# First full version of the DLRM tower: embedding gathers, bilinear pair interaction with split-precision matmuls, and a three-layer MLP on hand-placed semaphores

A Trainium2 kernel in raw Bass, reviewed for correctness before it was run.

## The reference

~~~python
import numpy as np
import jax
import jax.numpy as jnp
def _softmax(x, axis=-1):
    return jax.nn.softmax(x, axis=axis)
def _gelu(x):
    return jax.nn.gelu(x, approximate=True)
def _silu(x):
    return jax.nn.silu(x)
def _sigmoid(x):
    return jax.nn.sigmoid(x)
def _layernorm(x, axis=-1, eps=1e-05):
    m = jnp.mean(x, axis=axis, keepdims=True)
    v = jnp.var(x, axis=axis, keepdims=True)
    return (x - m) / jnp.sqrt(v + eps)
def _scatter_add(tgt, idx, src, axis=0):
    return tgt.at[idx].add(src)
def _segment_sum(src, seg, n):
    return jax.ops.segment_sum(src, seg, n)
kernel_name = 'mk_dlrm_tower_d1_rec_r8_09a21f'
def setup_inputs(seed: int=0):
    np.random.seed(seed)
    _w = jnp.asarray
    def _rec_inputs():
        import jax
        import jax.numpy as jnp
        _tk = jax.random.key(seed)
        dense_ctx = jax.random.normal(jax.random.fold_in(_tk, 190), (1024, 16), jnp.float32)
        ids = jnp.stack([jax.random.randint(jax.random.fold_in(_tk, 200 + f), (1024,), 0, v, jnp.int32) for f, v in enumerate([1000, 1000, 12500, 1250, 125000, 125000, 1000, 1250, 125000, 1000, 12500, 12500, 1000, 1250, 1250, 1250, 12500, 12500, 1250, 1000, 1250, 12500, 12500, 1000, 1250, 1250, 12500, 1000, 1000, 1000, 1000, 1000])], axis=1)
        tbl_0 = 0.05 * jax.random.normal(jax.random.fold_in(_tk, 500 + 0), (1000, 64), jnp.float32)
        tbl_1 = 0.05 * jax.random.normal(jax.random.fold_in(_tk, 500 + 1), (1000, 64), jnp.float32)
        tbl_2 = 0.05 * jax.random.normal(jax.random.fold_in(_tk, 500 + 2), (12500, 64), jnp.float32)
        tbl_3 = 0.05 * jax.random.normal(jax.random.fold_in(_tk, 500 + 3), (1250, 64), jnp.float32)
        tbl_4 = 0.05 * jax.random.normal(jax.random.fold_in(_tk, 500 + 4), (125000, 64), jnp.float32)
        tbl_5 = 0.05 * jax.random.normal(jax.random.fold_in(_tk, 500 + 5), (125000, 64), jnp.float32)
        tbl_6 = 0.05 * jax.random.normal(jax.random.fold_in(_tk, 500 + 6), (1000, 64), jnp.float32)
        tbl_7 = 0.05 * jax.random.normal(jax.random.fold_in(_tk, 500 + 7), (1250, 64), jnp.float32)
        tbl_8 = 0.05 * jax.random.normal(jax.random.fold_in(_tk, 500 + 8), (125000, 64), jnp.float32)
        tbl_9 = 0.05 * jax.random.normal(jax.random.fold_in(_tk, 500 + 9), (1000, 64), jnp.float32)
        tbl_10 = 0.05 * jax.random.normal(jax.random.fold_in(_tk, 500 + 10), (12500, 64), jnp.float32)
        tbl_11 = 0.05 * jax.random.normal(jax.random.fold_in(_tk, 500 + 11), (12500, 64), jnp.float32)
        tbl_12 = 0.05 * jax.random.normal(jax.random.fold_in(_tk, 500 + 12), (1000, 64), jnp.float32)
        tbl_13 = 0.05 * jax.random.normal(jax.random.fold_in(_tk, 500 + 13), (1250, 64), jnp.float32)
        tbl_14 = 0.05 * jax.random.normal(jax.random.fold_in(_tk, 500 + 14), (1250, 64), jnp.float32)
        tbl_15 = 0.05 * jax.random.normal(jax.random.fold_in(_tk, 500 + 15), (1250, 64), jnp.float32)
        tbl_16 = 0.05 * jax.random.normal(jax.random.fold_in(_tk, 500 + 16), (12500, 64), jnp.float32)
        tbl_17 = 0.05 * jax.random.normal(jax.random.fold_in(_tk, 500 + 17), (12500, 64), jnp.float32)
        tbl_18 = 0.05 * jax.random.normal(jax.random.fold_in(_tk, 500 + 18), (1250, 64), jnp.float32)
        tbl_19 = 0.05 * jax.random.normal(jax.random.fold_in(_tk, 500 + 19), (1000, 64), jnp.float32)
        tbl_20 = 0.05 * jax.random.normal(jax.random.fold_in(_tk, 500 + 20), (1250, 64), jnp.float32)
        tbl_21 = 0.05 * jax.random.normal(jax.random.fold_in(_tk, 500 + 21), (12500, 64), jnp.float32)
        tbl_22 = 0.05 * jax.random.normal(jax.random.fold_in(_tk, 500 + 22), (12500, 64), jnp.float32)
        tbl_23 = 0.05 * jax.random.normal(jax.random.fold_in(_tk, 500 + 23), (1000, 64), jnp.float32)
        tbl_24 = 0.05 * jax.random.normal(jax.random.fold_in(_tk, 500 + 24), (1250, 64), jnp.float32)
        tbl_25 = 0.05 * jax.random.normal(jax.random.fold_in(_tk, 500 + 25), (1250, 64), jnp.float32)
        tbl_26 = 0.05 * jax.random.normal(jax.random.fold_in(_tk, 500 + 26), (12500, 64), jnp.float32)
        tbl_27 = 0.05 * jax.random.normal(jax.random.fold_in(_tk, 500 + 27), (1000, 64), jnp.float32)
        tbl_28 = 0.05 * jax.random.normal(jax.random.fold_in(_tk, 500 + 28), (1000, 64), jnp.float32)
        tbl_29 = 0.05 * jax.random.normal(jax.random.fold_in(_tk, 500 + 29), (1000, 64), jnp.float32)
        tbl_30 = 0.05 * jax.random.normal(jax.random.fold_in(_tk, 500 + 30), (1000, 64), jnp.float32)
        tbl_31 = 0.05 * jax.random.normal(jax.random.fold_in(_tk, 500 + 31), (1000, 64), jnp.float32)
        _rk = jax.random.fold_in(_tk, 7)
        W_top1 = 0.0441942 * jax.random.normal(jax.random.fold_in(_tk, 801), (512, 512), jnp.float32)
        W_top2 = 0.0441942 * jax.random.normal(jax.random.fold_in(_tk, 802), (512, 256), jnp.float32)
        W_top3 = 0.0625 * jax.random.normal(jax.random.fold_in(_tk, 803), (256, 1), jnp.float32)
        b_top1 = jnp.zeros((512,), jnp.float32)
        b_top2 = jnp.zeros((256,), jnp.float32)
        return (dense_ctx, ids, tbl_0, tbl_1, tbl_2, tbl_3, tbl_4, tbl_5, tbl_6, tbl_7, tbl_8, tbl_9, tbl_10, tbl_11, tbl_12, tbl_13, tbl_14, tbl_15, tbl_16, tbl_17, tbl_18, tbl_19, tbl_20, tbl_21, tbl_22, tbl_23, tbl_24, tbl_25, tbl_26, tbl_27, tbl_28, tbl_29, tbl_30, tbl_31, W_top1, b_top1, W_top2, b_top2, W_top3)
    dense_ctx, ids, tbl_0, tbl_1, tbl_2, tbl_3, tbl_4, tbl_5, tbl_6, tbl_7, tbl_8, tbl_9, tbl_10, tbl_11, tbl_12, tbl_13, tbl_14, tbl_15, tbl_16, tbl_17, tbl_18, tbl_19, tbl_20, tbl_21, tbl_22, tbl_23, tbl_24, tbl_25, tbl_26, tbl_27, tbl_28, tbl_29, tbl_30, tbl_31, W_top1, b_top1, W_top2, b_top2, W_top3 = _rec_inputs()
    def _L0_rec_setup():
        import jax, jax.numpy as jnp
        import numpy as np
        key = jax.random.key(seed)
        k1, k2 = jax.random.split(key)
        B, F, D = (512, 32, 64)
        P = F * (F - 1) // 2
        x = jax.random.normal(k1, (B, F, D), dtype=jnp.float32)
        W = jax.random.normal(k2, (P, D, D), dtype=jnp.float32) * (1.0 / np.sqrt(D))
        return {'x': x, 'W': W}
    _L0_rec_all = _L0_rec_setup()
    _L0_rec_in = {k: v for k, v in _L0_rec_all.items() if k in ('W',)}
    del _L0_rec_all
    return {'dense_ctx': dense_ctx, 'ids': ids, 'tbl_0': tbl_0, 'tbl_1': tbl_1, 'tbl_2': tbl_2, 'tbl_3': tbl_3, 'tbl_4': tbl_4, 'tbl_5': tbl_5, 'tbl_6': tbl_6, 'tbl_7': tbl_7, 'tbl_8': tbl_8, 'tbl_9': tbl_9, 'tbl_10': tbl_10, 'tbl_11': tbl_11, 'tbl_12': tbl_12, 'tbl_13': tbl_13, 'tbl_14': tbl_14, 'tbl_15': tbl_15, 'tbl_16': tbl_16, 'tbl_17': tbl_17, 'tbl_18': tbl_18, 'tbl_19': tbl_19, 'tbl_20': tbl_20, 'tbl_21': tbl_21, 'tbl_22': tbl_22, 'tbl_23': tbl_23, 'tbl_24': tbl_24, 'tbl_25': tbl_25, 'tbl_26': tbl_26, 'tbl_27': tbl_27, 'tbl_28': tbl_28, 'tbl_29': tbl_29, 'tbl_30': tbl_30, 'tbl_31': tbl_31, 'W_top1': W_top1, 'b_top1': b_top1, 'W_top2': W_top2, 'b_top2': b_top2, 'W_top3': W_top3, 'L0_rec_W': _L0_rec_in['W']}
def reference(dense_ctx, ids, tbl_0, tbl_1, tbl_2, tbl_3, tbl_4, tbl_5, tbl_6, tbl_7, tbl_8, tbl_9, tbl_10, tbl_11, tbl_12, tbl_13, tbl_14, tbl_15, tbl_16, tbl_17, tbl_18, tbl_19, tbl_20, tbl_21, tbl_22, tbl_23, tbl_24, tbl_25, tbl_26, tbl_27, tbl_28, tbl_29, tbl_30, tbl_31, W_top1, b_top1, W_top2, b_top2, W_top3, L0_rec_W):
    import jax
    import jax.numpy as jnp
    def _L0_rec_ref(x, W):
        import jax, jax.numpy as jnp
        import numpy as np
        F = x.shape[1]
        idx_i, idx_j = np.triu_indices(F, k=1)
        xi = x[:, idx_i, :]
        xj = x[:, idx_j, :]
        left = jnp.einsum('bpd,pde->bpe', xi, W)
        out = jnp.sum(left * xj, axis=-1)
        return out
    e = jnp.stack([tbl_0[ids[:, 0]], tbl_1[ids[:, 1]], tbl_2[ids[:, 2]], tbl_3[ids[:, 3]], tbl_4[ids[:, 4]], tbl_5[ids[:, 5]], tbl_6[ids[:, 6]], tbl_7[ids[:, 7]], tbl_8[ids[:, 8]], tbl_9[ids[:, 9]], tbl_10[ids[:, 10]], tbl_11[ids[:, 11]], tbl_12[ids[:, 12]], tbl_13[ids[:, 13]], tbl_14[ids[:, 14]], tbl_15[ids[:, 15]], tbl_16[ids[:, 16]], tbl_17[ids[:, 17]], tbl_18[ids[:, 18]], tbl_19[ids[:, 19]], tbl_20[ids[:, 20]], tbl_21[ids[:, 21]], tbl_22[ids[:, 22]], tbl_23[ids[:, 23]], tbl_24[ids[:, 24]], tbl_25[ids[:, 25]], tbl_26[ids[:, 26]], tbl_27[ids[:, 27]], tbl_28[ids[:, 28]], tbl_29[ids[:, 29]], tbl_30[ids[:, 30]], tbl_31[ids[:, 31]]], axis=1)
    z = _L0_rec_ref(e, L0_rec_W)
    z = z.reshape(z.shape[0], -1)
    h = jnp.concatenate([z, dense_ctx], axis=1)
    h = jnp.maximum(h @ W_top1 + b_top1, 0.0)
    h = jnp.maximum(h @ W_top2 + b_top2, 0.0)
    y = h @ W_top3
    return y
_drawn_inputs = setup_inputs
def setup_inputs(seed=0):
    import zlib
    import numpy as np
    out = dict(_drawn_inputs(seed))
    spreads = {'b_top1': (0.0, 0.1), 'b_top2': (0.0, 0.1)}
    factors = {}
    for name, (base, spread) in spreads.items():
        noise = np.random.default_rng([zlib.crc32(name.encode()), seed]).standard_normal(out[name].shape)
        drawn = base * np.exp(spread * noise) if base else spread * noise
        out[name] = jnp.asarray(drawn.astype(out[name].dtype))
    for name, factor in factors.items():
        out[name] = (out[name] * factor).astype(out[name].dtype)
    return out
~~~

## The kernel

A first version; none has passed the check yet.

The kernel gathers 32 embeddings per sample, transposes them to feature-major form, and computes all 496 bilinear pair products for two half-batches of 512. Weights and embeddings are each split into a rounded float32r part and its remainder, so two fast matmuls replace one fp32 matmul. Products are summed over the embedding dimension by sliding-window ones matmuls that pack pair sums and context rows into four 128-row chunks, and W_top1 is gathered in the matching row order. One static plan gives the order of work on PE, DVE and ACT, and the first half's MLP is interleaved with the second half's pairs.

~~~python
from contextlib import ExitStack
import numpy as np
import concourse.bass as bass
from concourse import mybir
ALU = mybir.AluOpType
ACT = mybir.ActivationFunctionType
F32 = mybir.dt.float32
F32R = mybir.dt.float32r
P = 128
B = 1024
F = 32
D = 64
FP = F // 2
HB = 512
HALVES = B // HB
BT = HB // P
NPAIR = F * (F - 1) // 2
NCTX = 16
STEPS = FP * HALVES
UNITS = 2 * NPAIR // 4 + FP // 2
CHUNK = 64
CHUNKS = UNITS // CHUNK
H1, H2 = 512, 256
RING = 3
PRODS = 6
REDUCE_LAG = 2
REDUCE_BATCH = 4
RAW = 2
WSLOTS = 4
GATHERS = 4
def first_pair(i):
    return sum(F - 1 - a for a in range(i))
def step_of(g):
    return g // FP, FP - 1 - g % FP
def weights_of_step(g):
    h, m = step_of(g)
    return [(i, (F - 1) * h + F - 2 - i) for i in (2 * m + 1, 2 * m) if i < F - 1]
def groups_of_step(m):
    return [m] + list(range(FP - 1, m, -1))
def row_fields():
    rows = []
    for g in range(FP):
        m = step_of(g)[1]
        for k in groups_of_step(m):
            if k == m:
                rows.append((NPAIR + m, first_pair(2 * m)))
            else:
                for i in (2 * m, 2 * m + 1):
                    a = first_pair(i) + 2 * k - i - 1
                    rows.append((a, a + 1))
    return rows
def z_row(u):
    return 32 * (u % 4) + 2 * (u % CHUNK // 4)
def w1_rows():
    index = np.zeros((P, CHUNKS), np.int32)
    for u, (a, b) in enumerate(row_fields()):
        index[z_row(u), u // CHUNK] = a
        index[z_row(u) + 1, u // CHUNK] = b
    return index
def make_plan():
    plan, groups, units = [], [], 0
    done, diagonal = 0, -1
    def reduce_up_to(n):
        nonlocal done
        while done < n:
            plan.append(("reduce", done))
            done += 1
    plan += [("context", h) for h in range(HALVES)]
    plan += [("transpose", 0), ("split_x", 0)] + [("split_w", x) for x in weights_of_step(0)]
    for g in range(STEPS):
        h, m = step_of(g)
        ks = groups_of_step(m)
        nxt = []
        if g + 1 < STEPS:
            nxt = [("split_w", x) for x in weights_of_step(g + 1)]
            nxt = [("transpose", g + 1)] + nxt[:-1] + [("split_x", g + 1)] + nxt[-1:]
        at = max(0, len(ks) // 2 - 2) if len(ks) >= 6 else len(ks) - 1
        for n, k in enumerate(ks):
            own = 1 if k == m else 2
            if k == m:
                reduce_up_to(diagonal + 1)
                diagonal = len(groups)
            groups.append((g, k, units))
            units += own
            plan.append(("project", len(groups) - 1))
            if len(groups) - done >= REDUCE_LAG + REDUCE_BATCH:
                reduce_up_to(done + REDUCE_BATCH)
            if nxt and n >= at:
                plan.append(nxt.pop(0))
        plan += nxt
        if h == 1 and g % FP in (1, 2, 3):
            reduce_up_to(sum(FP - step_of(a)[1] for a in range(FP)))
            plan.append((f"layer{g % FP}", 0))
    reduce_up_to(len(groups))
    plan += [(f"layer{n}", HALVES - 1) for n in (1, 2, 3)]
    return plan, groups
def dlrm_tower(nc, dense_ctx, ids, tables, W, W1, b1, W2, b2, W3, w1_index, out):
    plan, groups = make_plan()
    last_of_chunk = {}
    for G, (g, k, u) in enumerate(groups):
        n = 1 if k == step_of(g)[1] else 2
        for x in range(u, u + n):
            if x % CHUNK == CHUNK - 1:
                last_of_chunk[G] = x // CHUNK
    ctx = ExitStack()
    with ctx:
        def sb(name, shape, dt=F32):
            return ctx.enter_context(nc.sbuf_tensor(name, shape, dt))
        def sem(name):
            return ctx.enter_context(nc.semaphore(name))
        ids_sb = sb("ids_sb", [P, HALVES * BT, F], mybir.dt.int32)
        w1_index_sb = sb("w1_index_sb", [P, CHUNKS], mybir.dt.int32)
        context_rows = sb("context_rows", [P, HALVES * BT, NCTX])
        gathered = sb("gathered", [P, GATHERS, BT, 2, D])
        raw_w = sb("raw_w", [D, RAW, F - 1, D])
        w_split = sb("w_split", [P, WSLOTS, F, D], F32R)
        x_hi = sb("x_hi", [P, 2, 2, HB], F32R)
        x_lo = sb("x_lo", [P, 2, 2, HB], F32R)
        X = sb("X", [P, FP, HB])
        products = sb("products", [P, PRODS, 2, HB])
        diagonal = sb("diagonal", [P, HALVES, HB])
        ident = sb("ident", [P, P])
        ones_window = sb("ones_window", [P, 62])
        diag_window = sb("diag_window", [P, FP, 62])
        z = sb("z", [P, CHUNKS, HB])
        h1 = sb("h1", [P, H1 // P, HB])
        h2 = sb("h2", [P, H2 // P, HB])
        w1_sb = sb("w1_sb", [P, CHUNKS, H1])
        w2_sb = sb("w2_sb", [P, H1 // P, H2])
        w3_sb = sb("w3_sb", [P, H2 // P])
        b1_sb = sb("b1_sb", [P, H1 // P])
        b2_sb = sb("b2_sb", [P, H2 // P])
        y = sb("y", [1, HALVES, HB])
        left = ctx.enter_context(nc.psum_tensor("left", [P, RING, 2, HB], F32))
        xT = ctx.enter_context(nc.psum_tensor("xT", [P, HB], F32))
        z_sum = ctx.enter_context(nc.psum_tensor("z_sum", [P, HB], F32))
        ids_loaded = sem("ids_loaded")
        index_loaded = sem("index_loaded")
        context_loaded = sem("context_loaded")
        w1_loaded = sem("w1_loaded")
        mlp_loaded = sem("mlp_loaded")
        raw_loaded = [sem(f"raw_loaded{r}") for r in range(RAW)]
        rows_gathered = [sem(f"rows_gathered{r}") for r in range(GATHERS)]
        constants_zeroed = sem("constants_zeroed")
        ident_ready = sem("ident_ready")
        windows_ready = sem("windows_ready")
        diagonal_zeroed = sem("diagonal_zeroed")
        split_zeroed = sem("split_zeroed")
        transposed = sem("transposed")
        context_placed = sem("context_placed")
        x_hi_natural = sem("x_hi_natural")
        x_copied = sem("x_copied")
        x_lo_natural = sem("x_lo_natural")
        x_split = sem("x_split")
        w_hi_ready = sem("w_hi_ready")
        w_lo_ready = sem("w_lo_ready")
        projected = sem("projected")
        multiplied = sem("multiplied")
        reduced = sem("reduced")
        z_copied = sem("z_copied")
        layer_summed = sem("layer_summed")
        layer_copied = sem("layer_copied")
        y_stored = sem("y_stored")
        slot, freed, use, mlp_piece = {}, [], 0, 0
        for what, n in plan:
            if what == "project":
                slot[what, n] = use
                freed.append((multiplied, n + 1))
                use += 1
            elif what.startswith("layer"):
                for piece in range(2 if what == "layer1" else 1):
                    slot[what, n, piece] = use
                    mlp_piece += 1
                    freed.append((layer_copied, mlp_piece))
                    use += 1
        def claim(eng, n):
            if n >= RING:
                eng.wait_ge(*freed[n - RING])
            return n % RING
        def groups_through(g):
            return sum(1 for x in groups if x[0] <= g)
        diag_group = [next(G for G, x in enumerate(groups) if x[0] == g) for g in range(STEPS)]
        last_use = {}
        for G, (g, k, u) in enumerate(groups):
            last_use[step_of(g)[0], k] = G
        def units_through(G):
            g, k, u = groups[G]
            return u + (1 if k == step_of(g)[1] else 2)
        block = ctx.enter_context(nc.Block())
        @block.sync
        def _(sp):
            sp.dma_start(ids_sb[:, :, :], ids.rearrange("(t p) f -> p t f", p=P)).then_inc(ids_loaded, 16)
            sp.dma_start(context_rows[:, :, :], dense_ctx.rearrange("(t p) f -> p t f", p=P)).then_inc(context_loaded, 16)
            sp.dma_start(w1_index_sb[:, :], w1_index).then_inc(index_loaded, 16)
            for g in range(STEPS):
                for i, n in weights_of_step(g):
                    pairs = F - 1 - i
                    if n >= RAW:
                        sp.wait_ge(w_hi_ready, n - RAW + 1)
                        sp.wait_ge(w_lo_ready, n - RAW + 1)
                    a = first_pair(i)
                    sp.dma_start(raw_w[:, n % RAW, 0:pairs, :],
                                 W[a:a + pairs].rearrange("p d e -> d p e")).then_inc(raw_loaded[n % RAW], 16)
                if g == 3:
                    sp.dma_start(w2_sb[:, :, :], W2.rearrange("(c p) n -> p c n", p=P)).then_inc(mlp_loaded, 16)
                    with nc.allow_non_contiguous_dma(reason="a few hundred words"):
                        sp.dma_start(w3_sb[:, :], W3.rearrange("(c p) n -> p (c n)", p=P)).then_inc(mlp_loaded, 16)
                        sp.dma_start(b1_sb[:, :], b1.rearrange("(c p) -> p c", p=P)).then_inc(mlp_loaded, 16)
                        sp.dma_start(b2_sb[:, :], b2.rearrange("(c p) -> p c", p=P)).then_inc(mlp_loaded, 16)
            for h in range(HALVES):
                sp.wait_ge(layer_copied, 4 * (h + 1))
                sp.dma_start(out[h * HB:(h + 1) * HB, :].rearrange("b o -> o b"), y[:, h, :]).then_inc(y_stored, 16)
            sp.wait_ge(y_stored, 16 * HALVES)
        @block.gpsimd
        def _(pool):
            nc.gpsimd.memset(ident[:, :], 0.0).then_inc(constants_zeroed, 1)
            nc.gpsimd.memset(ones_window[:, :], 0.0).then_inc(constants_zeroed, 1)
            nc.gpsimd.memset(diag_window[:, :, :], 0.0).then_inc(constants_zeroed, 1)
            pool.wait_ge(constants_zeroed, 3)
            nc.gpsimd.affine_select(out=ident[:, :], in_=ident[:, :], compare_op=ALU.not_equal, fill=1.0, base=0,
                                    pattern=[[-1, P]], channel_multiplier=1).then_inc(ident_ready, 1)
            pool.wait_ge(ids_loaded, 16)
            for g in range(STEPS):
                h, m = step_of(g)
                if g >= GATHERS:
                    pool.wait_ge(transposed, HALVES + g - GATHERS + 1)
                for odd in (0, 1):
                    for t in range(BT):
                        f = 2 * m + odd
                        pool.indirect_dma_start(
                            out=gathered[:, g % GATHERS, t, odd, :], out_offset=None, in_=tables[f],
                            in_offset=bass.IndirectOffsetOnAxis(ap=ids_sb[:, h * BT + t, f:f + 1], axis=0),
                        ).then_inc(rows_gathered[g % GATHERS], 16)
                if g == 6:
                    pool.wait_ge(index_loaded, 16)
                    for c in range(CHUNKS):
                        pool.indirect_dma_start(
                            out=w1_sb[:, c, :], out_offset=None, in_=W1,
                            in_offset=bass.IndirectOffsetOnAxis(ap=w1_index_sb[:, c:c + 1], axis=0),
                        ).then_inc(w1_loaded, 16)
        @block.vector
        def _(dve):
            nc.vector.memset(diagonal[:, :, :], 0.0).then_inc(diagonal_zeroed, 1)
            nc.vector.memset(w_split[:, 0:WSLOTS:2, 0, :].bitcast(F32), 0.0).then_inc(split_zeroed, 1)
            dve.wait_ge(constants_zeroed, 3)
            nc.vector.memset(ones_window[0:D, 30:31], 1.0).then_inc(windows_ready, 1)
            nc.vector.memset(ones_window[D:P, 31:32], 1.0).then_inc(windows_ready, 1)
            nc.vector.memset(diag_window[D:P, :, 31:32], 1.0).then_inc(windows_ready, 1)
            dve.wait_ge(ident_ready, 1)
            nc.vector.tensor_copy(diag_window[0:NCTX, :, 30], ident[0:NCTX, 0:FP]).then_inc(windows_ready, 1)
            def split_x(g):
                dve.wait_ge(x_hi_natural, 2 * (g + 1))
                dve.wait_ge(x_copied, g + 1)
                m = step_of(g)[1]
                for odd in (0, 1):
                    at = slice(D * odd, D * odd + D)
                    nc.vector.tensor_tensor(x_lo[at, g % 2, odd, :], X[at, m, :], x_hi[at, g % 2, odd, :].bitcast(F32),
                                            ALU.subtract).then_inc(x_lo_natural, 1)
            def split_w(i, n):
                dve.wait_ge(w_hi_ready, n + 1)
                a, pairs = 1 - i % 2, F - 1 - i
                nc.vector.tensor_tensor(w_split[D:P, i % WSLOTS, a:a + pairs, :], raw_w[:, n % RAW, 0:pairs, :],
                                        w_split[0:D, i % WSLOTS, a:a + pairs, :].bitcast(F32),
                                        ALU.subtract).then_inc(w_lo_ready, 1)
            def multiply(G):
                g, k, u = groups[G]
                h, m = step_of(g)
                s = slot["project", G] % RING
                dve.wait_ge(projected, G + 1)
                if k == m:
                    if g % FP == 0:
                        dve.wait_ge(context_placed, h + 1)
                    else:
                        dve.wait_ge(reduced, units_through(diag_group[g - 1]))
                    nc.vector.tensor_tensor(diagonal[D:P, h, :], left[D:P, s, 0, :], X[D:P, k, :],
                                            ALU.mult).then_inc(multiplied, 1)
                    return
                if G >= PRODS:
                    dve.wait_ge(reduced, units_through(G - PRODS))
                nc.vector.tensor_tensor(products[:, G % PRODS, :, :], left[:, s, :, :],
                                        X[:, k:k + 1, :].to_broadcast([P, 2, HB]), ALU.mult).then_inc(multiplied, 1)
            for what, n in plan:
                if what == "split_x":
                    split_x(n)
                elif what == "split_w":
                    split_w(*n)
                elif what == "project":
                    multiply(n)
        @block.scalar
        def _(act):
            def place_context(h):
                act.wait_ge(transposed, h + 1)
                act.wait_ge(diagonal_zeroed, 1)
                nc.scalar.activation(diagonal[0:NCTX, h, :], xT[0:NCTX, :], ACT.Copy).then_inc(context_placed, 1)
            def read_transposed(g):
                h, m = step_of(g)
                act.wait_ge(transposed, HALVES + g + 1)
                if g >= 2:
                    act.wait_ge(projected, groups_through(g - 2))
                for odd in (0, 1):
                    at = slice(D * odd, D * odd + D)
                    nc.scalar.activation(x_hi[at, g % 2, odd, :], xT[at, :], ACT.Copy).then_inc(x_hi_natural, 1)
                if h:
                    act.wait_ge(multiplied, last_use[h - 1, m] + 1)
                nc.scalar.activation(X[:, m, :], xT[:, :], ACT.Copy).then_inc(x_copied, 1)
                for odd in (0, 1):
                    at, other = slice(D * odd, D * odd + D), slice(D - D * odd, P - D * odd)
                    nc.scalar.activation(x_hi[other, g % 2, odd, :], xT[at, :], ACT.Copy).then_inc(x_split, 1)
            def double_lo(g):
                act.wait_ge(x_lo_natural, 2 * (g + 1))
                for odd in (0, 1):
                    at, other = slice(D * odd, D * odd + D), slice(D - D * odd, P - D * odd)
                    nc.scalar.activation(x_lo[other, g % 2, odd, :], x_lo[at, g % 2, odd, :].bitcast(F32),
                                         ACT.Copy).then_inc(x_split, 1)
            def round_w(i, n):
                g = FP * (n // (F - 1)) + FP - 1 - i // 2
                act.wait_ge(raw_loaded[n % RAW], 16 * (n // RAW + 1))
                if g >= 2:
                    act.wait_ge(projected, groups_through(g - 2))
                a, pairs = 1 - i % 2, F - 1 - i
                nc.scalar.activation(w_split[0:D, i % WSLOTS, a:a + pairs, :], raw_w[:, n % RAW, 0:pairs, :],
                                     ACT.Copy).then_inc(w_hi_ready, 1)
            def copy_z(G):
                c = last_of_chunk[G]
                act.wait_ge(reduced, CHUNK * (c + 1))
                if c >= CHUNKS:
                    act.wait_ge(layer_summed, 4 * (c // CHUNKS - 1) + 2)
                nc.scalar.activation(z[:, c % CHUNKS, :], z_sum[:, :], ACT.Copy).then_inc(z_copied, 1)
            def relu(what, h, piece):
                s = slot[what, h, piece] % RING
                n = 4 * h + {"layer1": 0, "layer2": 2}[what] + piece
                act.wait_ge(layer_summed, n + 1)
                act.wait_ge(mlp_loaded, 64)
                for j in (0, 1):
                    c = 2 * piece + j
                    to, bias = (h1, b1_sb) if what == "layer1" else (h2, b2_sb)
                    ins = nc.scalar.activation(to[:, c, :], left[:, s, j, :], ACT.Relu, bias=bias[:, c:c + 1])
                ins.then_inc(layer_copied, 1)
            for what, n in plan:
                if what == "context":
                    place_context(n)
                elif what == "transpose":
                    read_transposed(n)
                elif what == "split_x":
                    double_lo(n)
                elif what == "split_w":
                    round_w(*n)
                elif what == "reduce" and n in last_of_chunk:
                    copy_z(n)
                elif what in ("layer1", "layer2"):
                    for piece in range(2 if what == "layer1" else 1):
                        relu(what, n, piece)
                elif what == "layer3":
                    act.wait_ge(layer_summed, 4 * n + 4)
                    nc.scalar.activation(y[:, n, :], left[0:1, slot[what, n, 0] % RING, 0, :],
                                         ACT.Copy).then_inc(layer_copied, 1)
        @block.tensor
        def _(pe):
            def transpose_context(h):
                if h == 0:
                    pe.wait_ge(ident_ready, 1)
                    pe.wait_ge(context_loaded, 16)
                else:
                    pe.wait_ge(context_placed, h)
                for t in range(BT):
                    ins = nc.tensor.transpose(xT[0:NCTX, t * P:(t + 1) * P], context_rows[:, h * BT + t, :], ident[:, :])
                ins.then_inc(transposed, 1)
            def transpose_x(g):
                pe.wait_ge(rows_gathered[g % GATHERS], 16 * 2 * BT * (g // GATHERS + 1))
                if g == 0:
                    pe.wait_ge(context_placed, HALVES)
                else:
                    pe.wait_ge(x_split, 4 * (g - 1) + 2)
                for t in range(BT):
                    ins = nc.tensor.transpose(xT[:, t * P:(t + 1) * P],
                                              gathered[:, g % GATHERS, t, :, :].rearrange("p a d -> p (a d)"), ident[:, :])
                ins.then_inc(transposed, 1)
            def project(G):
                g, k, u = groups[G]
                m = step_of(g)[1]
                if k == m:
                    pe.wait_ge(x_split, 4 * (g + 1))
                    pe.wait_ge(w_lo_ready, weights_of_step(g)[-1][1] + 1)
                    pe.wait_ge(split_zeroed, 1)
                s = claim(pe, slot["project", G])
                for odd in ([0] if k == m else [0, 1]):
                    a = 2 * (k - m - odd)
                    w = w_split[:, (2 * m + odd) % WSLOTS, a:a + 2, :].rearrange("p a e -> p (a e)")
                    nc.tensor.matmul(left[:, s, odd, :], w, x_hi[:, g % 2, odd, :], start=True, stop=False)
                    ins = nc.tensor.matmul(left[:, s, odd, :], w, x_lo[:, g % 2, odd, :], start=False, stop=True)
                ins.then_inc(projected, 1)
            def reduce(G):
                g, k, u = groups[G]
                h, m = step_of(g)
                if G == 0:
                    pe.wait_ge(windows_ready, 4)
                pe.wait_ge(multiplied, G + 1)
                told = 0
                for j in range(1 if k == m else 2):
                    v = u + j
                    q, t = v % 4, v % CHUNK // 4
                    if v % CHUNK == 0 and v:
                        pe.wait_ge(z_copied, v // CHUNK)
                    window = diag_window[:, m, :] if k == m else ones_window[:, :]
                    ins = nc.tensor.matmul(z_sum[32 * q:32 * q + 32, :], window[:, 30 - 2 * t:62 - 2 * t],
                                           diagonal[:, h, :] if k == m else products[:, G % PRODS, j, :],
                                           start=(t == 0), stop=(t == CHUNK // 4 - 1))
                    if v % CHUNK == CHUNK - 1 and v + 1 < units_through(G):
                        ins.then_inc(reduced, 1)
                        told += 1
                ins.then_inc(reduced, j + 1 - told)
            def layer(what, h):
                stationary, moving, chunks = {
                    "layer1": (w1_sb, z, CHUNKS), "layer2": (w2_sb, h1, H1 // P), "layer3": (w3_sb, h2, H2 // P)}[what]
                if what == "layer1":
                    pe.wait_ge(w1_loaded, 16 * CHUNKS)
                    pe.wait_ge(z_copied, CHUNKS * (h + 1))
                elif what == "layer2":
                    pe.wait_ge(mlp_loaded, 64)
                    pe.wait_ge(layer_copied, 4 * h + 2)
                else:
                    pe.wait_ge(layer_copied, 4 * h + 3)
                for piece in range(2 if what == "layer1" else 1):
                    s = claim(pe, slot[what, h, piece])
                    for j in range(1 if what == "layer3" else 2):
                        n = 2 * piece + j
                        for c in range(chunks):
                            if what == "layer3":
                                to, w = left[0:1, s, 0, :], w3_sb[:, c:c + 1]
                            else:
                                to, w = left[:, s, j, :], stationary[:, c, n * P:(n + 1) * P]
                            ins = nc.tensor.matmul(to, w, moving[:, c, :], start=(c == 0), stop=(c == chunks - 1))
                    ins.then_inc(layer_summed, 1)
            for what, n in plan:
                if what == "context":
                    transpose_context(n)
                elif what == "transpose":
                    transpose_x(n)
                elif what == "project":
                    project(n)
                elif what == "reduce":
                    reduce(n)
                elif what.startswith("layer"):
                    layer(what, n)
def kernel(**inputs):
    import concourse.bacc as _bacc
    from concourse.bass_utils import run_bass_kernel_spmd as _run
    nc = _bacc.Bacc("TRN2", target_bir_lowering=False, num_devices=1)
    arrays = {}
    def given(name, a):
        a = np.ascontiguousarray(a)
        arrays[f"in_{name}_dram"] = a
        return nc.dram_tensor(f"in_{name}_dram", a.shape, mybir.dt.from_np(a.dtype), kind="ExternalInput").ap()
    tables = [given(f"tbl_{f}", inputs[f"tbl_{f}"]) for f in range(F)]
    args = [given(n, inputs[n]) for n in ("L0_rec_W", "W_top1", "b_top1", "W_top2", "b_top2", "W_top3")]
    ctx_and_ids = [given(n, inputs[n]) for n in ("dense_ctx", "ids")]
    index = given("w1_rows", w1_rows())
    out = nc.dram_tensor("out_0_dram", (B, 1), F32, kind="ExternalOutput").ap()
    dlrm_tower(nc, *ctx_and_ids, tables, *args, index, out)
    r = _run(nc, [arrays], core_ids=[0])
    return r.results[0]["out_0_dram"]
~~~

## The check

The check is the build for the chip, then a run in the instruction-level simulator with its race detector on. The run must end, and the outputs must be finite and agree with the reference within bounds. The ways it can end:

A. it passes
B. a data race: two accesses to the same memory (SBUF, PSUM or DRAM) that nothing orders, a PSUM bank conflict among them
C. a semaphore race: a wait that different increments can meet, or an increment or clear that is not ordered with a wait and can change what the wait sees
D. deadlock or hang: instructions wait on each other for ever, whether the build finds the cycle, the simulator stops, or the run times out
E. NaN or inf turns up in an output or on the way
F. wrong values: finite, but they differ from the reference by more than the check allows
G. a read of memory that was never written or still holds another tile's data, or an access out of bounds
H. the build refuses the kernel: no space, an operand or instruction that the hardware rules do not allow, or a check of the builder such as low-precision accumulation
I. the chip stops the program with an error

## The review, before the run

**Space.** `left` takes 3×2 PSUM banks, and `xT` and `z_sum` one each, which is exactly eight. SBUF comes to about 178 KB per partition, inside the roughly 208 KiB usable.

**Plan order and deadlock.** Every wait points to work earlier in the plan.
- Before `project` G at most five groups are unreduced, so `done >= G-5`. `multiply(G)` needs `units_through(G - PRODS)`, meaning group G-6 reduced, which PE has already issued.
- The diagonal buffer needs the previous diagonal group reduced, and `reduce_up_to(diagonal + 1)` precedes the next diagonal project.
- `claim` waits on `freed[n - RING]`. Projects and MLP pieces enter that list in plan order, with four `layer_copied` increments per half.

**Chunk boundaries.** Units after n steps number n². Boundary 64 falls at a step's end. Boundaries 128 and 192 fall after a pair starting on an even unit (122…127, 170…191), so no group straddles a chunk. `copy_z` waits `CHUNK * (c + 1)`, and PE waits `z_copied` before rewriting `z_sum`. Chunk 4 overwrites `z` only after `layer_summed` reaches 2. It closes at step 23, while layer 1 is issued after step 17.

**Buffer reuse.**
- `x_hi`/`x_lo` slot g%2: ACT waits `projected >= groups_through(g - 2)`, and DVE inherits that through `x_hi_natural`.
- `w_split` slot i%4: the previous owner is weight i+4, step g-2. Across halves, i=30 follows i=2 (step 14) and i=29 follows i=1 (step 15), so the same wait holds.
- `X[:, m]` in half 1 waits `last_use[h - 1, m] + 1`, for example 122 for m=15. Project 121 precedes that transpose in the plan.
- `xT`: `x_split >= 4*(g-1)+2` means all ACT reads of step g-1 are finished.
- `raw_w`: SP waits for both the hi and lo consumers. `gathered`: Pool waits for the transpose of step g-4.

**Semaphores.** Each counter has one producing engine or queue. The DMA counters wait for full totals: 128 per gather step, 64 for `mlp_loaded`, 64 for `w1_loaded`. A ring slot's next DMAs start only after the previous total has been observed.

**Indices.** Even i starts at column 1 behind a zero column, and odd i starts at column 0. `a = 2 * (k - m - odd)` therefore selects partners 2k and 2k+1 in both cases. Window slice `30-2t:62-2t` puts ones at rows 2t and 2t+1, matching `z_row`. Diagonal units carry context row m and pair (2m, 2m+1), matching `(NPAIR + m, first_pair(2 * m))`. All 512 W_top1 rows are covered once.

**PSUM accumulation.** Four groups are open in `z_sum` at once, one per 32-partition quadrant. The Trainium skill's "PSUM — Partial Sum Buffer" page says a starting matmul clears written-bits for its bank and the quadrants it writes, so these groups are independent. Every start covers all 32 rows.

**Uninitialised reads.** `diagonal`, both windows and the zero columns are set and waited for. The lower half of `w_split` is filled by `split_w`. The DVE zeroing is ordered before ACT's weight writes because ACT has already waited on `x_lo_natural`.

**Same-engine hazards.** The ident memset and `affine_select` are separated by a wait. `relu` signals only on its second activation, which relies on ACT completing in order.

**Numerics.** hi·hi, lo·hi, hi·lo and lo·lo are all summed, so the result is near fp32. Reductions and the MLP are plain fp32.

**Least trust.** The build is the weakest ground.
- `memset(w_split[...].bitcast(F32), 0.0)` is the one producer of a float32r operand that does not write float32r.
- `z_sum[32 * q:32 * q + 32, :]` reaches output partition 96 with the tile position left to be inferred. The skill's "TensorE: Matmul & The Clock Gate" page lists 96 as legal.
- `ins.then_inc(reduced, j + 1 - told)` adds 2 from a compute instruction, where the guide's usual step is 1.
- `"(c p) n -> p (c n)"` merges a size-1 dimension over a stride of 128.

None of these is shown to be forbidden.

A 0.57, B 0.07, C 0.02, D 0.03, E 0.01, F 0.04, G 0.02, H 0.22, I 0.02.

Forecast: A

## The result

The version passed the check.

## Why

The result is a pass. No earlier try and no run with a part left out is shown, so the reasons below come from the code. The failures described for small slips are not run.

**Order of reductions.** The diagonal product goes into one buffer per half, and its rewrite waits with `dve.wait_ge(reduced, units_through(diag_group[g - 1]))`. The plan puts `reduce_up_to(diagonal + 1)` before the next diagonal project, so PE reaches that reduction in time.
- Without that line the first reduction would follow project 5.
- In code order, PE would have project 3 before reduce 0. Project 3 waits for step 2's `x_split`, which needs `split_x(2)`, and that follows multiply 1 on DVE. DVE's multiply 1 would wait for reduce 0. Neither could move (not run).

**Products ring.** Before project G the plan leaves at most five groups unreduced. Group G-6, which `reduced, units_through(G - PRODS)` asks for, is therefore already behind PE.

**X across the halves.** `act.wait_ge(multiplied, last_use[h - 1, m] + 1)` holds back the overwrite of `X`. Groups after n steps number n(n+1)/2, so step 15 starts at group 120. X block 15 is last read by group 121, and the wait is for 122. The earlier wait, `groups_through(g - 2)`, gives only 120 projects for step 16 and does not by itself cover that read. For step 16 PE's stream covers it as well: transpose 16 follows project 126 in the plan, and that project's `claim` waits for `multiplied` to reach 124.

**The xT bank.** The next transpose waits `x_split, 4 * (g - 1) + 2`. ACT raises `x_split` twice at the end of `read_transposed` and twice in `double_lo`, in plan order. The value is reached only after all five reads of `xT`. Without the `+ 2`, step g-2's increments would meet this wait, but PE would still be held: the diagonal project of step g-1 comes before transpose g in the plan and waits for `x_split` to reach 4*g (not run).

**Diagonal zeroing.** DVE clears `diagonal` and later writes rows D:P of it. Its wait on `context_placed` comes after ACT's wait on `diagonal_zeroed`, so a semaphore chain orders even these two writes from one engine.

**z_sum.** Units after n steps number n². Units 64, 128, 192 and 256 each begin a new group. `copy_z` waits for `CHUNK * (c + 1)`, and PE waits on `z_copied` before the next chunk's first unit. Each quadrant's first unit has `t == 0`, so all four groups start fresh, each in its own quadrant. Because no group straddles a chunk, the `told` branch is never taken.

**Slots of left.** Projects and MLP pieces share one `use` counter and one `freed` list in plan order. The two MLP passes add four `layer_copied` increments each, which matches `4 * (h + 1)` on SP.

**Indices.** Even i sits at column 1 behind a zero column, and odd i sits at column 0. `a = 2 * (k - m - odd)` then picks partners 2k and 2k+1 in both cases. `z_row`, which `w1_rows` uses to place the entries of `row_fields`, and the window slice `30 - 2 * t:62 - 2 * t` agree on row 2t of a quadrant, so the gathered rows of W1 match z.

**Split.** Stationary rows hold hi above lo, and the two matmuls stream x_hi and then x_lo, each duplicated in both halves. All four partial products are summed. The output was within the bounds, but the margin is not shown.

The build took the four forms the review doubted: the bitcast memset, output partition 96, an increment of 2, and the `w3_sb` view. The pass does not say whether every wait is needed, nor how much slack the rings have.

## On a chip

The code relies on how the chip rounds to float32r, and nothing shown says how closely the simulator matches that. `relu` raises `layer_copied` only on its second activation; the Trainium skill's page "PSUM — Partial Sum Buffer" calls the ScalarE queue strict FIFO but states completion order only for matmuls. No chip run is shown.

## The review in hindsight

The forecast was right. What decided it was counting with real numbers: five unreduced groups against six product buffers, n² units against chunk ends, 122 against project 121, and `4*(g-1)+2` against ACT's increments. Each tied a reuse to a line of code, though for `X` at step 16 and for `xT` other waits in PE's stream order it too.

One step was sound but beside the point. The review says "The DVE zeroing is ordered before ACT's weight writes because ACT has already waited on `x_lo_natural`." No order is needed there. The memset touches only column 0 of slots 0 and 2. Even i writes from column 1, and odd i uses slots 1 and 3, so no byte is written by both. What matters is PE's read, and `pe.wait_ge(split_zeroed, 1)` orders it.

One place was passed over. `diagonal` is written twice by DVE, first the memset and then the multiply. The review says only that it is "set and waited for" and does not name the chain through `diagonal_zeroed` and `context_placed`.

Most of the remaining doubt, 0.22, went to the build over four named forms. The review itself noted that none was shown to be forbidden, and the build accepted all of them.

## What to carry to other kernels

When one static plan drives several engines, check each buffer's reuse wait against the place in the plan where its producer runs: the wait must point to work that engine has already reached, or can reach without the waiter. Turn the wait values into numbers at the corner trips, such as the first step of the second half and the chunk ends. Where several accumulation groups are open in one PSUM bank at once, each begun by a starting matmul, check that each has its own 32-partition quadrant.
